# A change to a kernel

A Trainium2 kernel in raw Bass. Each change is traced through the code before it is run; then its result is given, and at the end why.

## The inputs

From the reference program:

~~~python
kernel_name = 'mk_prb_d1_jaxref_r4_8a2246'
~~~

The reference program's inputs, by name, type and shape:

~~~text
L0_attn_x: float32 [8, 1024, 256]
L0_attn_Wq: float32 [256, 256]
L0_attn_bq: float32 [256]
L0_attn_Wk: float32 [256, 256]
L0_attn_bk: float32 [256]
L0_attn_Wv: float32 [256, 256]
L0_attn_bv: float32 [256]
L0_attn_Wo: float32 [256, 256]
L0_attn_bo: float32 [256]
L0_attn_head_gates: float32 [16]
L0_attn_rel_bias: float32 [255, 16]
L0_ffn_k0: bool [512, 1024]
L0_ffn_k1: bool [1024, 1024]
L0_ffn_k2: bool [1024, 256]
L0_ffn_s0: float32 []
L0_ffn_s1: float32 []
L0_ffn_s2: float32 []
~~~

## The kernel

This version passes the check below. Parts that the changes do not touch are left out, as marked.

~~~python
from contextlib import ExitStack
import concourse.bass as bass
from concourse import mybir
F32 = mybir.dt.float32
BF16 = mybir.dt.bfloat16
U8 = mybir.dt.uint8
ALU = mybir.AluOpType
ACT = mybir.ActivationFunctionType
P = 128
H, D = 16, 16
TOPK = 32
MAXPOS = 128
EPS = 1e-5
NEG = -3.0e38
HQ = 4
PD = 32
BAND = 5
QROWS = 96
PAIRS = [(0, 0), (0, 1), (1, 0), (1, 1), (0, 2), (2, 0)]
def holder(tick):
    def hold(eng, sem, value):
        eng.wait_ge(sem, value)
        if not isinstance(value, int):
            eng.sem_inc(tick, 1)
    return hold
def attention_ffn_kernel(nc, x, Wq, bq, Wk, bk, Wv, bv, Wo, bo, gates, rel, k0, k1, k2, s0, s1, s2, out):
    B, T, C = x.shape
    F0, F1 = k0.shape[1], k1.shape[1]
    KB = T // P
    NCH = B * 2
    CH = T // 2
    CT = CH // P
    CK = C // P
    QUADS = H // HQ
    TILES = KB * HQ
    BW = BAND * P
    FV = T // 2 + 2 * P
    assert CK == 2 and H * D == C and F0 == 1024 and F1 == 1024
    fvec = nc.dram_tensor("fvec", [H, FV], F32).ap()
    toep = nc.dram_tensor("toep", [H, P, 3 * BW], BF16).ap()
    q_parts = nc.dram_tensor("q_parts", [B, 3, C, T], BF16).ap()
    k_parts = nc.dram_tensor("k_parts", [B, 3, C, T], BF16).ap()
    v_pad = nc.dram_tensor("v_pad", [B, P, H, KB, PD], F32).ap()
    far_q = nc.dram_tensor("far_q", [3, KB, H, T], BF16).ap()
    block_of_key = nc.dram_tensor("block_of_key", [KB, T], BF16).ap()
    resid = nc.dram_tensor("resid", [B, T, C], F32).ap()
    nc.disable_value_cache = True
    with ExitStack() as whole:
        def tensors(ctx):
            return (lambda n, s, d=F32: ctx.enter_context(nc.sbuf_tensor(n, s, d)),
                    lambda n, s, d=F32: ctx.enter_context(nc.psum_tensor(n, s, d)),
                    lambda n: ctx.enter_context(nc.semaphore(n)))
        sb, _, _ = tensors(whole)
        ident = sb("ident", [P, P])
        flip = sb("flip", [P, P], BF16)
        woT = sb("woT", [P, QUADS, C])
        with ExitStack() as early:
            sbe, _, _ = tensors(early)
            wT = sbe("wT", [P, 3, CK, C])
# ... lines 60 to 65 left out
            scales = sbe("scales", [P, 3])
            with ExitStack() as ctx:
                setup(nc, tensors(ctx), locals())
            with ExitStack() as ctx:
                project(nc, tensors(ctx), locals())
        with ExitStack() as ctx:
            attend(nc, tensors(ctx), locals())
def setup(nc, makers, g):
    sb, psum, sem = makers
# ... lines 75 to 79 left out
    C, T, KB, CK, QUADS, BW, FV = (g[n] for n in ("C", "T", "KB", "CK", "QUADS", "BW", "FV"))
    NR = 2 * MAXPOS - 1
# ... lines 82 to 99 left out
    ps_w = psum("ps_w", [P, 3, CK, C])
    ps_o = psum("ps_o", [P, QUADS, C])
    loaded = sem("loaded")
    rel_loaded = sem("rel_loaded")
# ... lines 104 to 115 left out
    LOADS = 15 * 16
    with nc.Block() as block:
        @block.sync
        def _(sp):
            with nc.allow_non_contiguous_dma("short vectors"):
                sp.dma_start(relT[:, :], rel.rearrange("r h -> h r")).then_inc(rel_loaded, 16)
                sp.dma_start(far[:, 0, :], rel[0, :].partition_broadcast(KB)).then_inc(rel_loaded, 16)
                sp.dma_start(far[:, 1, :], rel[NR - 1, :].partition_broadcast(KB)).then_inc(rel_loaded, 16)
                for n, w in enumerate((Wq, Wk, Wv, Wo)):
                    sp.dma_start(w_nat[:, n, :, :], w.rearrange("(o p) i -> p o i", p=P)).then_inc(loaded, 16)
                for dst, src in ((kb0, k0), (kb1, k1), (kb2, k2)):
                    sp.dma_start(dst[:, :, :], src.rearrange("(k p) n -> p k n", p=P)).then_inc(loaded, 16)
                for n, b in enumerate((bq, bk)):
                    sp.dma_start(bqk[:, n, :], b.rearrange("(m p) -> p m", p=P)).then_inc(loaded, 16)
                sp.dma_start(bvB[:, :], bv.partition_broadcast(P)).then_inc(loaded, 16)
                sp.dma_start(boB[:, :], bo.partition_broadcast(P)).then_inc(loaded, 16)
                sp.dma_start(gateB[:, :], gates.partition_broadcast(P)).then_inc(loaded, 16)
                for n, s in enumerate((s0, s1, s2)):
                    sp.dma_start(scales[:, n:n + 1], s.partition_broadcast(P)).then_inc(loaded, 16)
            sp.wait_ge(table_done, 1)
            sp.dma_start(fvec, fv[:, :]).then_inc(table_out, 16)
            sp.wait_ge(table_out, 16)
            for n in range(H // 4):
                if n:
                    sp.wait_ge(band_done, n)
                for h in range(4 * n, 4 * n + 4):
                    src = bass.AP(tensor=fvec.tensor, offset=h * FV, ap=[[1, P], [1, BW]])
                    sp.dma_start(t_f[:, h % 4, :], src).then_inc(band_in, 16)
                sp.wait_ge(band_done, n + 1)
                sp.dma_start(toep[4 * n:4 * n + 4].rearrange("h p c -> p h c"),
                             t_part[:, :, :, :].rearrange("p h s c -> p h (s c)")).then_inc(band_out, 16)
            sp.wait_ge(ident_done, 3)
            sp.dma_start(block_of_key, onehot[:, :, :].rearrange("r b c -> r (b c)")).then_inc(far_out, 16)
            for s in range(3):
                sp.wait_ge(far_done, s + 1)
                sp.dma_start(far_q[s], f_wide[:, :, :, :].rearrange("r h i c -> r h (i c)")).then_inc(far_out, 16)
            sp.wait_ge(far_out, 64)
            sp.wait_ge(band_out, 16 * (H // 4))
        @block.gpsimd
        def _(pool):
            def link(ins, count=[0]):
                count[0] += 1
                ins.then_inc(pool_step, 1)
                pool.wait_ge(pool_step, count[0])
            link(pool.memset(ident[:, :], 0.0))
            pool.affine_select(out=ident[:, :], in_=ident[:, :], compare_op=ALU.not_equal, fill=1.0,
                               base=0, pattern=[[-1, P]], channel_multiplier=1).then_inc(ident_done, 1)
            link(pool.memset(flip[:, :], 0.0))
            pool.affine_select(out=flip[:, :], in_=flip[:, :], compare_op=ALU.not_equal, fill=1.0,
                               base=1 - P, pattern=[[1, P]], channel_multiplier=1)
            link(pool.memset(onehot[:, :, :], 1.0))
            pool.affine_select(out=onehot[:, :, :], in_=onehot[:, :, :], compare_op=ALU.is_equal, fill=0.0,
                               base=0, pattern=[[-1, KB], [0, P]], channel_multiplier=1).then_inc(ident_done, 1)
            link(pool.memset(m_lo[:, :], 1.0))
            link(pool.memset(m_hi[:, :], 1.0))
            link(pool.affine_select(out=m_lo[:, :], in_=m_lo[:, :], compare_op=ALU.is_ge, fill=0.0,
                                    base=-4, pattern=[[1, KB]], channel_multiplier=-1))
            pool.affine_select(out=m_hi[:, :], in_=m_hi[:, :], compare_op=ALU.is_ge, fill=0.0,
                               base=-2, pattern=[[-1, KB]], channel_multiplier=1).then_inc(ident_done, 1)
        @block.vector
        def _(dve):
            def link(ins, count=[0]):
                count[0] += 1
                ins.then_inc(dve_step, 1)
                dve.wait_ge(dve_step, count[0])
            def parts(dst, src):
                link(dve.tensor_copy(dst(0), src))
                link(dve.tensor_tensor(src, src, dst(0), ALU.subtract))
                link(dve.tensor_copy(dst(1), src))
                link(dve.tensor_tensor(src, src, dst(1), ALU.subtract))
                return dve.tensor_copy(dst(2), src)
            dve.wait_ge(rel_loaded, 48)
            a = FV - 1 - P - 2 * NR
            dve.tensor_copy(fv[:, 0:a], relT[:, 0:1].broadcast_to([H, a]))
            dve.tensor_copy(fv[:, a:a + NR], relT[:, :])
            dve.tensor_copy(fv[:, a + NR:a + 2 * NR], relT[:, :])
            dve.tensor_copy(fv[:, a + 2 * NR:FV], relT[:, NR - 1:NR].broadcast_to([H, FV - a - 2 * NR]))\
               .then_inc(table_done, 1)
            dve.wait_ge(loaded, LOADS)
            link(dve.memset(wo_pad[:, :, :, :], 0.0))
            for o in range(CK):
                dve.tensor_tensor(wo_pad[:, o, :, 0:D], w_nat[:, 3, o, :].rearrange("p (h d) -> p h d", d=D),
                                  gateB[:, :].unsqueeze(2).broadcast_to([P, H, D]), ALU.mult)\
                   .then_inc(wo_ready, 1)
            dve.tensor_tensor(w0[:, :, :], kb0[:, 0:CK, :], kb0[:, CK:2 * CK, :], ALU.subtract)
            for dst, src in ((w1, kb1), (w2, kb2)):
                dve.tensor_scalar(dst[:, :, :], src[:, :, :], 2.0, -1.0, ALU.mult, ALU.add)
            dve.tensor_scalar(scales[:, 0:1], scales[:, 0:1], 4.0, None, ALU.mult)
            dve.tensor_scalar(scales[:, 1:2], scales[:, 1:2], 2.0, None, ALU.mult)
            dve.tensor_scalar(bqk[:, 0, :], bqk[:, 0, :], D ** -0.5, None, ALU.mult)
            for n in range(H // 4):
                dve.wait_ge(band_in, 64 * (n + 1))
                if n:
                    dve.wait_ge(band_out, 16 * n)
                parts(lambda s: t_part[:, :, s, :], t_f[:, :, :]).then_inc(band_done, 1)
            dve.wait_ge(ident_done, 3)
            lo = far[:, 0, :].unsqueeze(2).broadcast_to([KB, H, KB])
            hi = far[:, 1, :].unsqueeze(2).broadcast_to([KB, H, KB])
            link(dve.tensor_tensor(f_a[:, :, :], lo, m_lo[:, :].unsqueeze(1).broadcast_to([KB, H, KB]), ALU.mult))
            link(dve.tensor_tensor(f_b[:, :, :], hi, m_hi[:, :].unsqueeze(1).broadcast_to([KB, H, KB]), ALU.mult))
            link(dve.tensor_tensor(f_a[:, :, :], f_a[:, :, :], f_b[:, :, :], ALU.add))
            link(parts(lambda s: f_part[:, s, :, :], f_a[:, :, :]))
            for s in range(3):
                if s:
                    dve.wait_ge(far_out, 16 * (s + 1))
                dve.tensor_copy(f_wide[:, :, :, :],
                                f_part[:, s, :, :].unsqueeze(3).broadcast_to([KB, H, KB, P]))\
                   .then_inc(far_done, 1)
        @block.tensor
        def _(pe):
            pe.wait_ge(loaded, LOADS)
            pe.wait_ge(ident_done, 1)
            for w in range(3):
                for kk in range(CK):
                    for o in range(CK):
                        last = pe.transpose(ps_w[:, w, kk, o * P:(o + 1) * P],
                                            w_nat[:, w, o, kk * P:(kk + 1) * P], ident[:, :])
            last.then_inc(turned, 1)
            pe.wait_ge(wo_ready, CK)
            for q in range(QUADS):
                for o in range(CK):
                    last = pe.transpose(ps_o[:, q, o * P:(o + 1) * P],
                                        wo_pad[:, o, q * HQ:(q + 1) * HQ, :].rearrange("p h d -> p (h d)"),
                                        ident[:, :])
            last.then_inc(turned, 1)
        @block.scalar
        def _(act):
            act.wait_ge(turned, 1)
            for w in range(3):
                act.activation(wT[:, w, :, :], ps_w[:, w, :, :], ACT.Copy)
            act.wait_ge(turned, 2)
            for q in range(QUADS):
                act.activation(woT[:, q, :], ps_o[:, q, :], ACT.Copy)
def project(nc, makers, g):
    sb, psum, sem = makers
# ... lines 251 to 253 left out
    C, CK, CT, CH, NCH, F0, F1 = (g[n] for n in ("C", "CK", "CT", "CH", "NCH", "F0", "F1"))
    FK = F0 // P
    QK = 2 * CK
    WIDE = QK + 2 * FK
    SLIM = 2 * CT
# ... lines 259 to 295 left out
    hold = holder(sem("tick"))
    DVE_STEPS = CT + CT + 5 + 1
    def chunks(eng, body):
        body(0, True, False)
        with eng.Fori(1, NCH - 1) as c:
            body(c, False, False)
        body(NCH - 1, False, True)
    with nc.Block() as block:
        @block.sync
        def _(sp):
            def load_x(c):
                sp.dma_start(xt[:, :, :], x[c // 2].rearrange("(h t p) e -> h p t e", p=P, h=2)[c % 2])\
                  .then_inc(x_in, 16)
            def body(c, first, last):
                if not last:
                    sp.wait_ge(x_used, 2 * (c + 1))
                    load_x(c + 1)
                for n in range(QK):
                    sp.wait_ge(parts_ready, c * QK + n + 1)
                    dst = (q_parts if n < CK else k_parts)[c // 2].rearrange(
                        "s (m p) (h t) -> h m p s t", p=P, h=2)[c % 2, n % CK]
                    sp.dma_start(dst, part[:, n % 2, :, :]).then_inc(parts_out[n % 2], 16)
                sp.wait_ge(slim_taken, c * SLIM + CT)
                sp.dma_start(v_pad[c // 2].rearrange("p h (f k) d -> f p h (k d)", f=2)[c % 2],
                             vt[:, :, :, :].rearrange("p h k d -> p h (k d)")).then_inc(v_out, 16)
                sp.wait_ge(slim_taken, (c + 1) * SLIM)
                sp.dma_start(resid[c // 2].rearrange("(h t p) e -> h p t e", p=P, h=2)[c % 2], res[:, :, :])\
                  .then_inc(res_out, 16)
            load_x(0)
            chunks(sp, body)
            for n in range(2):
                sp.wait_ge(parts_out[n], 16 * NCH * QK // 2)
            sp.wait_ge(v_out, 16 * NCH)
            sp.wait_ge(res_out, 16 * NCH)
        @block.gpsimd
        def _(pool):
            pool.memset(vt[:, :, :, :], 0.0).then_inc(xbo_ready, 1)
            def add_bias(c):
                hold(pool, x_in, 16 * (c + 1))
                pool.tensor_tensor(xbo[:, :, :], xt[:, :, :],
                                   boB[:, :].unsqueeze(1).broadcast_to([P, CT, C]), ALU.add)\
                    .then_inc(xbo_ready, 1)
                hold(pool, xbo_ready, c + 2)
                pool.sem_inc(x_used, 1)
            def body(c, first, last):
                for n in range(QK):
                    hold(pool, wide_taken, c * WIDE + n + 1)
                    if not (first and n < 2):
                        hold(pool, parts_out[n % 2], 16 * (c * (QK // 2) + n // 2))
                    src, dst = piece[:, n % 2, :], part[:, n % 2, :, :]
                    steps = (c * QK + n) * 4
                    pool.tensor_copy(dst[:, 0, :], src).then_inc(pool_step, 1)
                    hold(pool, pool_step, steps + 1)
                    pool.tensor_tensor(src, src, dst[:, 0, :], ALU.subtract).then_inc(pool_step, 1)
                    hold(pool, pool_step, steps + 2)
                    pool.tensor_copy(dst[:, 1, :], src).then_inc(pool_step, 1)
                    hold(pool, pool_step, steps + 3)
                    pool.tensor_tensor(src, src, dst[:, 1, :], ALU.subtract).then_inc(pool_step, 1)
                    hold(pool, pool_step, steps + 4)
                    pool.tensor_copy(dst[:, 2, :], src).then_inc(parts_ready, 1)
                if not last:
                    hold(pool, slim_taken, (c + 1) * SLIM)
                    add_bias(c + 1)
            add_bias(0)
            chunks(pool, body)
        @block.vector
        def _(dve):
            def norm(c):
                base = c * DVE_STEPS
                hold(dve, x_in, 16 * (c + 1))
                for t in range(CT):
                    dve.bn_stats(stats[:, t, :], xt[:, t, :]).then_inc(dve_step, 1)
                hold(dve, dve_step, base + CT)
                for t in range(CT):
                    dve.bn_aggr(mv[:, t, :], stats[:, t, :]).then_inc(dve_step, 1)
                hold(dve, dve_step, base + 2 * CT)
                dve.tensor_scalar(var[:, :], mv[:, :, 1], EPS, None, ALU.add).then_inc(var_ready, 1)
                hold(dve, std_ready, c + 1)
                dve.reciprocal(rstd[:, :], std[:, :]).then_inc(dve_step, 1)
                hold(dve, dve_step, base + 2 * CT + 1)
                dve.tensor_tensor(newt[:, :], rstd[:, :], rstd[:, :], ALU.mult).then_inc(dve_step, 1)
                hold(dve, dve_step, base + 2 * CT + 2)
                dve.tensor_tensor(newt[:, :], newt[:, :], var[:, :], ALU.mult).then_inc(dve_step, 1)
                hold(dve, dve_step, base + 2 * CT + 3)
                dve.tensor_scalar(newt[:, :], newt[:, :], -0.5, 1.5, ALU.mult, ALU.add).then_inc(dve_step, 1)
                hold(dve, dve_step, base + 2 * CT + 4)
                dve.tensor_tensor(rstd[:, :], rstd[:, :], newt[:, :], ALU.mult).then_inc(dve_step, 1)
                hold(dve, dve_step, base + 2 * CT + 5)
                for t in range(CT):
                    last = dve.tensor_scalar(xn[:, t, :], xt[:, t, :], mv[:, t, 0:1], rstd[:, t:t + 1],
                                             ALU.subtract, ALU.mult)
                    if t == CT - 1:
                        last.then_inc(xn_ready, 1)
                hold(dve, xn_ready, c + 1)
                dve.sem_inc(x_used, 1)
                dve.sem_inc(dve_step, 1)
            def body(c, first, last):
                if not first:
                    hold(dve, v_out, 16 * c)
                for t in range(CT):
                    hold(dve, slim_ready, c * SLIM + t + 1)
                    dve.tensor_tensor(vt[:, :, t, 0:D],
                                      ps_slim[:, t % 2, 0:C].rearrange("p (h d) -> p h d", d=D),
                                      bvB[:, :].rearrange("p (h d) -> p h d", d=D), ALU.add)\
                       .then_inc(slim_taken, 1)
                if not last:
                    hold(dve, x_turned, c + 1)
                    norm(c + 1)
                hold(dve, xbo_ready, c + 2)
                if not first:
                    hold(dve, res_out, 16 * c)
                for t in range(CT):
                    hold(dve, slim_ready, c * SLIM + CT + t + 1)
                    dve.scalar_tensor_tensor(out=res[:, t, :], in0=ps_slim[:, t % 2, 0:C],
                                             scalar=scales[:, 2:3], in1=xbo[:, t, :],
                                             op0=ALU.mult, op1=ALU.add).then_inc(slim_taken, 1)
            norm(0)
            hold(dve, xbo_ready, 1)
            chunks(dve, body)
        @block.scalar
        def _(act):
            def root(c):
                act.wait_ge(var_ready, c + 1)
                act.activation(std[:, :], var[:, :], ACT.Sqrt).then_inc(std_ready, 1)
            def body(c, first, last):
                act.wait_ge(x_turned, c + 1)
                for kk in range(CK):
                    act.activation(xnT[:, kk, :], ps_x[:, kk, :], ACT.Copy).then_inc(xnT_ready, 1)
                for u in range(WIDE):
                    act.wait_ge(wide_ready, c * WIDE + u + 1)
                    src = ps_wide[:, u % 2, :]
                    if u < QK:
                        if not (first and u < 2):
                            act.wait_ge(parts_ready, c * QK + u - 1)
                        w, m = u // CK, u % CK
                        act.activation(piece[:, u % 2, :], src, ACT.Identity, bias=bqk[:, w, m:m + 1],
                                       scale=D ** -0.5 if w == 0 else 1.0).then_inc(wide_taken, 1)
                    else:
                        layer, m = (u - QK) // FK, (u - QK) % FK
                        dst = (h0, h1)[layer]
                        act.activation(dst[:, m, :], src, ACT.Relu, scale=scales[:, layer:layer + 1])\
                           .then_inc(wide_taken, 1)
                    if u == QK and not last:
                        root(c + 1)
            root(0)
            chunks(act, body)
        @block.tensor
        def _(pe):
            def body(c, first, last):
                pe.wait_ge(xn_ready, c + 1)
                if not first:
                    pe.wait_ge(xnT_ready, CK * c)
                for kk in range(CK):
                    for t in range(CT):
                        tr = pe.transpose(ps_x[:, kk, t * P:(t + 1) * P], xn[:, t, kk * P:(kk + 1) * P],
                                          ident[:, :])
                tr.then_inc(x_turned, 1)
                pe.wait_ge(xnT_ready, CK * (c + 1))
                def wide(u, k, lhs, rhs):
                    if not (first and u < 2):
                        pe.wait_ge(wide_taken, c * WIDE + u - 1)
                    for n in range(k):
                        mm = pe.matmul(ps_wide[:, u % 2, :], lhs(n), rhs(n), start=(n == 0), stop=(n == k - 1))
                    mm.then_inc(wide_ready, 1)
                def slim(u, k, lhs, rhs):
                    if not (first and u < 2):
                        pe.wait_ge(slim_taken, c * SLIM + u - 1)
                    for n in range(k):
                        mm = pe.matmul(ps_slim[:, u % 2, 0:C], lhs(n), rhs(n), start=(n == 0), stop=(n == k - 1))
                    mm.then_inc(slim_ready, 1)
                for u in range(QK):
                    w, m = u // CK, u % CK
                    wide(u, CK, lambda n: wT[:, w, n, m * P:(m + 1) * P], lambda n: xnT[:, n, :])
                for t in range(CT):
                    slim(t, CK, lambda n: xnT[:, n, t * P:(t + 1) * P], lambda n: wT[:, 2, n, :])
                for m in range(FK):
                    wide(QK + m, CK, lambda n: w0[:, n, m * P:(m + 1) * P], lambda n: xnT[:, n, :])
                pe.wait_ge(wide_taken, c * WIDE + QK + FK)
                for m in range(FK):
                    wide(QK + FK + m, FK, lambda n: w1[:, n, m * P:(m + 1) * P], lambda n: h0[:, n, :])
                pe.wait_ge(wide_taken, (c + 1) * WIDE)
                for t in range(CT):
                    slim(CT + t, FK, lambda n: h1[:, n, t * P:(t + 1) * P], lambda n: w2[:, n, :])
            chunks(pe, body)
def attend(nc, makers, g):
    sb, psum, sem = makers
    ident, flip, woT, out = (g[n] for n in ("ident", "flip", "woT", "out"))
    toep, q_parts, k_parts, v_pad, far_q, block_of_key, resid = (
        g[n] for n in ("toep", "q_parts", "k_parts", "v_pad", "far_q", "block_of_key", "resid"))
    B, T, C, KB, QUADS, TILES, BW = (g[n] for n in ("B", "T", "C", "KB", "QUADS", "TILES", "BW"))
    NQ = B * QUADS
    NT = NQ * TILES
    K_ROWS = QROWS + 3 * KB
    PV_LAG, OUT_LAG = 9, 11
    q_sb = sb("q_sb", [P, 2, HQ, T], BF16)
    k_sb = sb("k_sb", [P, 2, HQ, T], BF16)
    band = sb("band", [P, 2, HQ, 3, BW], BF16)
    v_sb = sb("v_sb", [P, HQ, KB, PD])
    s_sb = sb("s_sb", [P, 4, T])
    work = sb("work", [P, T])
    e_sb = sb("e_sb", [P, 4, T])
    pT = sb("pT", [P, 2, HQ, KB, P])
    top = sb("top", [P, 4, TOPK])
    neg_max = sb("neg_max", [P, 4])
    den = sb("den", [P, 2, HQ])
    rden = sb("rden", [P, 2, HQ])
    rwide = sb("rwide", [P, HQ, PD])
    oT = sb("oT", [P, P])
    rT = sb("rT", [P, P])
    attnT = sb("attnT", [P, 2, P])
    y = sb("y", [P, 2, C])
    acc = sb("acc", [P, 2, KB, C])
    ps_s = psum("ps_s", [P, 2, T])
    ps_t = psum("ps_t", [P, 2, 512])
    ps_o = psum("ps_o2", [P, 512])
    ps_y = psum("ps_y", [P, 512])
    qkt_in = [sem("qkt_in0"), sem("qkt_in1")]
    v_in = sem("v_in")
    once_in = sem("once_in")
    acc_in = sem("acc_in")
    out_sent = sem("out_sent")
    s_ready = sem("s_ready")
    s_taken = sem("s_taken")
    top_step = sem("top_step")
    max_ready = sem("max_ready")
    neg_ready = sem("neg_ready")
    e_ready = sem("e_ready")
    p_ready = sem("p_ready")
    p_turned = sem("p_turned")
    pT_ready = sem("pT_ready")
    rden_ready = sem("rden_ready")
    rwide_ready = sem("rwide_ready")
    pv_ready = sem("pv_ready")
    pv_taken = sem("pv_taken")
    attn_ready = sem("attn_ready")
    y_ready = sem("y_ready")
    y_taken = sem("y_taken")
    acc_ready = sem("acc_ready")
    hold = holder(sem("tick2"))
    QKT = 16 * (2 * len(PAIRS) + 2)
    def quads(eng, body, lag):
        for i in range(TILES):
            body(0, i, True)
        with eng.Fori(1, NQ) as q:
            for i in range(TILES):
                body(q, i, False)
        if lag:
            for i in range(lag):
                body(NQ, i, False)
    with nc.Block() as block:
        @block.sync
        def _(sp):
            def load_qkt(b, hq, slot):
                h = HQ * hq
                sem_ = qkt_in[slot]
                for r, (a, c) in enumerate(PAIRS):
                    for dst, src, s in ((q_sb, q_parts, a), (k_sb, k_parts, c)):
                        sp.dma_start(dst[D * r:D * (r + 1), slot, :, :],
                                     src[b, s, h * D:(h + HQ) * D, :].rearrange("(j d) t -> d j t", d=D))\
                          .then_inc(sem_, 16)
                sp.dma_start(q_sb[QROWS:K_ROWS, slot, :, :],
                             far_q[:, :, h:h + HQ, :].rearrange("s r j t -> (s r) j t")).then_inc(sem_, 16)
                sp.dma_start(band[:, slot, :, :, :].rearrange("p j s c -> p j (s c)"),
                             toep[h:h + HQ].rearrange("h p c -> p h c")).then_inc(sem_, 16)
            def load_v(b, hq):
                sp.dma_start(v_sb[:, :, :, :].rearrange("p j k d -> p (j k d)"),
                             v_pad[b, :, HQ * hq:HQ * (hq + 1)].rearrange("p j k d -> p (j k d)"))\
                  .then_inc(v_in, 16)
            def load_acc(b, slot):
                sp.dma_start(acc[:, slot, :, :], resid[b].rearrange("(t p) e -> p t e", p=P)).then_inc(acc_in, 16)
            def send(b, slot):
                sp.wait_ge(acc_ready, (b + 1) * QUADS * KB)
                sp.dma_start(out[b].rearrange("(t p) e -> p t e", p=P), acc[:, slot, :, :]).then_inc(out_sent, 16)
                sp.wait_ge(out_sent, 16 * (b + 1))
            for s in range(3):
                sp.dma_start(k_sb[QROWS + KB * s:QROWS + KB * (s + 1), :, :, :].rearrange("r a j t -> r (a j) t"),
                             block_of_key.unsqueeze(1).broadcast_to([KB, 2 * HQ, T])).then_inc(once_in, 16)
            load_qkt(0, 0, 0)
            load_v(0, 0)
            load_acc(0, 0)
            load_qkt(0, 1, 1)
            def batch(b, first, last):
                for hq in range(QUADS):
                    n = b * QUADS + hq
                    if not (first and hq == 0):
                        sp.wait_ge(pv_ready, n * KB)
                        load_v(b, hq)
                        if not (last and hq == QUADS - 1):
                            sp.wait_ge(s_ready, n * TILES)
                            nh = (hq + 1) % QUADS
                            load_qkt(b + (1 if nh == 0 else 0), nh, nh % 2)
                    if hq == 1:
                        if not first:
                            send(b - 1, (b + 1) % 2)
                        if not last:
                            load_acc(b + 1, (b + 1) % 2)
            batch(0, True, False)
            with sp.Fori(1, B - 1) as b:
                batch(b, False, False)
            batch(B - 1, False, True)
            send(B - 1, (B - 1) % 2)
        @block.tensor
        def _(pe):
            def scores(q, i):
                qi, j, slot = i // HQ, i % HQ, q % 2
                t = q * TILES + i
                ps = ps_s[:, i % 2, :]
                near = range(max(qi - 3, 0), min(qi + 2, KB))
                for half in range(2):
                    blocks = [k for k in near if k // 4 == half]
                    mm = pe.matmul(ps[:, half * 512:(half + 1) * 512],
                                   q_sb[0:K_ROWS, slot, j, qi * P:(qi + 1) * P],
                                   k_sb[0:K_ROWS, slot, j, half * 512:(half + 1) * 512],
                                   start=True, stop=not blocks)
                    for s in range(3 if blocks else 0):
                        c = (blocks[0] - qi + 3) * P
                        w = len(blocks) * P
                        mm = pe.matmul(ps[:, blocks[0] * P:blocks[0] * P + w], flip[:, :],
                                       band[:, slot, j, s, c:c + w], start=False, stop=(s == 2))
                mm.then_inc(s_ready, 1)
            def turn(t, i):
                for half in range(2):
                    if not (isinstance(t, int) and t == 0):
                        pe.wait_ge(pT_ready, 2 * t - 1 + half)
                    for k in range(4 * half, 4 * half + 4):
                        tr = pe.transpose(ps_t[:, half, (k % 4) * P:(k % 4 + 1) * P],
                                          e_sb[:, i % 4, k * P:(k + 1) * P], ident[:, :])
                    tr.then_inc(p_turned, 1)
            def body(q, i, first):
                t = q * TILES + i
                over = isinstance(q, int) and q == NQ
                if not over:
                    if i == 0:
                        if first:
                            pe.wait_ge(once_in, 48)
                        if isinstance(q, int):
                            pe.wait_ge(qkt_in[q % 2], QKT * (q // 2 + 1))
                        else:
                            pe.wait_ge(qkt_in[0], QKT * ((q + 2) // 2))
                            pe.wait_ge(qkt_in[1], QKT * ((q + 1) // 2))
                    if not (first and i < 2):
                        pe.wait_ge(s_taken, t - 1)
                    scores(q, i)
                if not (first and i < 4) and not (over and i >= 4):
                    pe.wait_ge(p_ready, t - 3)
                    turn(t - 4, i)
                if i % HQ == PV_LAG % HQ and not (first and i < PV_LAG) and not (over and i >= PV_LAG):
                    m = q * KB + (i - PV_LAG) // HQ
                    mp = ((i - PV_LAG) // HQ) % 2
                    if i == PV_LAG:
                        pe.wait_ge(v_in, 16 * (q + 1))
                    pe.wait_ge(pT_ready, 2 * HQ * (m + 1))
                    if not (first and i == PV_LAG):
                        pe.wait_ge(pv_taken, m)
                    for k in range(KB):
                        for j in range(HQ):
                            mm = pe.matmul(ps_o[PD * j:PD * (j + 1), 0:P], v_sb[:, j, k, :], pT[:, mp, j, k, :],
                                           start=(k == 0), stop=(k == KB - 1))
                    pe.wait_ge(rwide_ready, m + 1)
                    mm = pe.transpose(ps_o[:, P:2 * P], rwide[:, :, :].rearrange("p j d -> p (j d)"), ident[:, :])
                    mm.then_inc(pv_ready, 1)
                if i % HQ == OUT_LAG % HQ and not (first and i < OUT_LAG) and not (over and i >= OUT_LAG):
                    m = q * KB + (i - OUT_LAG) // HQ
                    mp = ((i - OUT_LAG) // HQ) % 2
                    hq = q % QUADS if i >= OUT_LAG else (q + QUADS - 1) % QUADS
                    pe.wait_ge(attn_ready, m + 1)
                    if not (first and i == OUT_LAG):
                        pe.wait_ge(y_taken, m)
                    pe.matmul(ps_y[:, 0:C], attnT[:, mp, :], woT[:, hq, :], start=True, stop=True)\
                      .then_inc(y_ready, 1)
            quads(pe, body, OUT_LAG)
        @block.scalar
        def _(act):
            def body(q, i, first):
                t = q * TILES + i
                over = isinstance(q, int) and q == NQ
                if not over:
                    act.wait_ge(s_ready, t + 1)
                    if not (first and i < 4):
                        act.wait_ge(p_ready, t - 3)
                    act.activation(s_sb[:, i % 4, :], ps_s[:, i % 2, :], ACT.Copy).then_inc(s_taken, 1)
                if not (first and i < 2) and not (over and i >= 2):
                    act.wait_ge(neg_ready, t - 1)
                    if not (first and i < 6):
                        act.wait_ge(p_turned, 2 * (t - 5))
                    act.activation(e_sb[:, (i - 2) % 4, :], s_sb[:, (i - 2) % 4, :], ACT.Exp,
                                   bias=neg_max[:, (i - 2) % 4:(i - 2) % 4 + 1]).then_inc(e_ready, 1)
                if not (first and i < 4) and not (over and i >= 4):
                    mp, j = ((i - 4) // HQ) % 2, i % HQ
                    if not (first and i < 12):
                        act.wait_ge(pv_ready, q * KB + (i - 12) // HQ + 1)
                    for half in range(2):
                        act.wait_ge(p_turned, 2 * (t - 4) + 1 + half)
                        act.activation(pT[:, mp, j, 4 * half:4 * half + 4, :], ps_t[:, half, :], ACT.Copy)\
                           .then_inc(pT_ready, 1)
                if i % HQ == (PV_LAG + 1) % HQ and not (first and i < PV_LAG + 1) and not (over and i > PV_LAG):
                    m = q * KB + (i - PV_LAG - 1) // HQ
                    act.wait_ge(pv_ready, m + 1)
                    if not (first and i == PV_LAG + 1):
                        act.wait_ge(attn_ready, m)
                    act.activation(oT[:, :], ps_o[:, 0:P], ACT.Copy)
                    act.activation(rT[:, :], ps_o[:, P:2 * P], ACT.Copy).then_inc(pv_taken, 1)
                if i % HQ == OUT_LAG % HQ and not (first and i < OUT_LAG + HQ):
                    m = q * KB + (i - OUT_LAG - HQ) // HQ
                    act.wait_ge(y_ready, m + 1)
                    if not (first and i < OUT_LAG + 3 * HQ):
                        act.wait_ge(acc_ready, m - 1)
                    act.activation(y[:, ((i - OUT_LAG - HQ) // HQ) % 2, :], ps_y[:, 0:C], ACT.Copy)\
                       .then_inc(y_taken, 1)
            quads(act, body, OUT_LAG + HQ)
        @block.gpsimd
        def _(pool):
            def body(q, i, first):
                t = q * TILES + i
                over = isinstance(q, int) and q == NQ
                if not over:
                    hold(pool, max_ready, t + 1)
                    if not (first and i < 4):
                        hold(pool, e_ready, t - 3)
                    pool.tensor_scalar(neg_max[:, i % 4:i % 4 + 1], top[:, i % 4, 0:1], -1.0, None, ALU.mult)\
                        .then_inc(neg_ready, 1)
                if i % HQ == 0 and not (first and i < HQ):
                    m = q * KB + i // HQ - 1
                    if not (over and i > 0):
                        hold(pool, rden_ready, m + 1)
                        if not (first and i < 2 * HQ):
                            hold(pool, pv_ready, m)
                        pool.tensor_copy(rwide[:, :, :],
                                         rden[:, (i // HQ - 1) % 2, :].unsqueeze(2).broadcast_to([P, HQ, PD]))\
                            .then_inc(rwide_ready, 1)
                if i % HQ == (PV_LAG + 1) % HQ and not (first and i < PV_LAG + 1) and not (over and i > PV_LAG):
                    m = q * KB + (i - PV_LAG - 1) // HQ
                    mp = ((i - PV_LAG - 1) // HQ) % 2
                    hold(pool, pv_taken, m + 1)
                    if not (first and i < PV_LAG + 1 + 2 * HQ):
                        hold(pool, y_ready, m - 1)
                    pool.tensor_tensor(attnT[:, mp, :], oT[:, :], rT[:, :], ALU.mult).then_inc(attn_ready, 1)
                if i % HQ == (OUT_LAG + 1) % HQ and not (first and i < OUT_LAG + 1 + HQ):
                    m = q * KB + (i - OUT_LAG - HQ - 1) // HQ
                    tile = (i - OUT_LAG - HQ - 1) // HQ
                    batch = (q // QUADS) if tile >= 0 else ((q + QUADS - 1) // QUADS - 1)
                    batch = (m // (KB * QUADS))
                    if tile % KB == 0:
                        hold(pool, acc_in, 16 * (batch + 1))
                    hold(pool, y_taken, m + 1)
                    a = acc[:, batch % 2, tile % KB, :]
                    pool.tensor_tensor(a, a, y[:, tile % 2, :], ALU.add).then_inc(acc_ready, 1)
            quads(pool, body, OUT_LAG + HQ)
        @block.vector
        def _(dve):
            STEPS = 6
            def body(q, i, first):
                t = q * TILES + i
                over = isinstance(q, int) and q == NQ
                s, w, tp = s_sb[:, i % 4, :], work[:, :], top[:, i % 4, :]
                hold(dve, s_taken, t + 1)
                if not (first and i < 4):
                    hold(dve, neg_ready, t - 3)
                dve.max(tp[:, 0:8], s).then_inc(max_ready, 1)
                hold(dve, max_ready, t + 1)
                for n in range(1, TOPK // 8):
                    dve.match_replace(w, tp[:, 8 * n - 8:8 * n], s if n == 1 else w, NEG).then_inc(top_step, 1)
                    dve.wait_ge(top_step, 2 * n - 1)
                    dve.max(tp[:, 8 * n:8 * n + 8], w).then_inc(top_step, 1)
                    dve.wait_ge(top_step, 2 * n)
                dve.wait_ge(e_ready, t + 1)
                dve.sem_inc(top_step, -STEPS)
                e = e_sb[:, i % 4, :]
                mp, j = (i // HQ) % 2, i % HQ
                dve.scalar_tensor_tensor(out=e, in0=s, scalar=tp[:, TOPK - 1:TOPK], in1=e, op0=ALU.is_ge,
                                         op1=ALU.mult, accum_out=den[:, mp, j:j + 1]).then_inc(p_ready, 1)
                if j == HQ - 1:
                    hold(dve, p_ready, t + 1)
                    if not (first and i < 3 * HQ):
                        hold(dve, rwide_ready, q * KB + i // HQ - 1)
                    dve.reciprocal(rden[:, mp, :], den[:, mp, :]).then_inc(rden_ready, 1)
            quads(dve, body, 0)
_INS = ["L0_attn_x", "L0_attn_Wq", "L0_attn_bq", "L0_attn_Wk", "L0_attn_bk", "L0_attn_Wv", "L0_attn_bv",
        "L0_attn_Wo", "L0_attn_bo", "L0_attn_head_gates", "L0_attn_rel_bias", "L0_ffn_k0", "L0_ffn_k1",
        "L0_ffn_k2", "L0_ffn_s0", "L0_ffn_s1", "L0_ffn_s2"]
def kernel(**inputs):
    import numpy as _np
    import concourse.bacc as _bacc
    from concourse import mybir as _mybir
    from concourse.bass_utils import run_bass_kernel_spmd as _run
    nc = _bacc.Bacc("TRN2", target_bir_lowering=False, num_devices=1)
    arrays, args = {}, []
    for name in _INS:
        a = _np.ascontiguousarray(inputs[name])
        a = a.reshape(a.shape or (1,))
        arrays[f"in_{name}_dram"] = a
        args.append(nc.dram_tensor(f"in_{name}_dram", a.shape, _mybir.dt.from_np(a.dtype), kind="ExternalInput").ap())
    out = nc.dram_tensor("out_0_dram", inputs["L0_attn_x"].shape, F32, kind="ExternalOutput").ap()
    attention_ffn_kernel(nc, *args, out)
    r = _run(nc, [arrays], core_ids=[0])
    return r.results[0]["out_0_dram"]
~~~

## The check

Each version is built for the chip and then run in the instruction-level simulator with its race detector on. The run must end, and the outputs must be finite and agree with the reference within bounds. A version can fail by a data race, a semaphore race, a deadlock, NaN or inf, wrong values, a read of memory that it has not written, or a refusal by the build. The simulator fills memory that was never written with NaN and refuses most reads of bytes that still belong to an earlier tile.

## Change 1, to the kernel above

~~~diff
--- before.py
+++ after.py
@@ -12,6 +12,7 @@
 MAXPOS = 128
 EPS = 1e-5
 NEG = -3.0e38
+CHUNKS = 18
 HQ = 4
 PD = 32
 BAND = 5
@@ -493,6 +494,12 @@
     v_sb = sb("v_sb", [P, HQ, KB, PD])
     s_sb = sb("s_sb", [P, 4, T])
     work = sb("work", [P, T])
+    cand = sb("cand", [P, 4, CHUNKS, 8])
+    rest = sb("rest", [P, CHUNKS * 8])
+    above = sb("above", [P, CHUNKS])
+    hides = sb("hides", [P, 2])
+    hidden_sb = sb("hidden_sb", [1, 4])
+    ones = sb("ones", [P, 1])
     e_sb = sb("e_sb", [P, 4, T])
     pT = sb("pT", [P, 2, HQ, KB, P])
     top = sb("top", [P, 4, TOPK])
@@ -517,6 +524,12 @@
     s_ready = sem("s_ready")
     s_taken = sem("s_taken")
     top_step = sem("top_step")
+    cand_ready = sem("cand_ready")
+    exact_step = sem("exact_step")
+    hides_ready = sem("hides_ready")
+    hidden_ready = sem("hidden_ready")
+    hidden_in = sem("hidden_in")
+    ones_ready = sem("ones_ready")
     max_ready = sem("max_ready")
     neg_ready = sem("neg_ready")
     e_ready = sem("e_ready")
@@ -636,6 +649,14 @@
                     if not (first and i < 2):
                         pe.wait_ge(s_taken, t - 1)
                     scores(q, i)
+                if not (first and i < 2) and not (over and i >= 2):
+                    if first and i == 2:
+                        pe.wait_ge(ones_ready, 1)
+                    pe.wait_ge(hides_ready, t - 1)
+                    if not (first and i < 3):
+                        pe.wait_ge(hidden_in, t - 2)
+                    pe.matmul(ps_y[0:1, C:C + 1], hides[:, i % 2:i % 2 + 1], ones[:, :],
+                              start=True, stop=True).then_inc(hidden_ready, 1)
                 if not (first and i < 4) and not (over and i >= 4):
                     pe.wait_ge(p_ready, t - 3)
                     turn(t - 4, i)
@@ -688,6 +709,10 @@
                         act.wait_ge(p_turned, 2 * (t - 4) + 1 + half)
                         act.activation(pT[:, mp, j, 4 * half:4 * half + 4, :], ps_t[:, half, :], ACT.Copy)\
                            .then_inc(pT_ready, 1)
+                if not (first and i < 2) and not (over and i >= 2):
+                    act.wait_ge(hidden_ready, t - 1)
+                    act.activation(hidden_sb[:, (i - 2) % 4:(i - 2) % 4 + 1], ps_y[0:1, C:C + 1], ACT.Copy)\
+                       .then_inc(hidden_in, 1)
                 if i % HQ == (PV_LAG + 1) % HQ and not (first and i < PV_LAG + 1) and not (over and i > PV_LAG):
                     m = q * KB + (i - PV_LAG - 1) // HQ
                     act.wait_ge(pv_ready, m + 1)
@@ -705,6 +730,7 @@
             quads(act, body, OUT_LAG + HQ)
         @block.gpsimd
         def _(pool):
+            pool.memset(ones[:, :], 1.0).then_inc(ones_ready, 1)
             def body(q, i, first):
                 t = q * TILES + i
                 over = isinstance(q, int) and q == NQ
@@ -743,33 +769,80 @@
             quads(pool, body, OUT_LAG + HQ)
         @block.vector
         def _(dve):
-            STEPS = 6
+            CHAIN = 2 * (TOPK // 8) - 1
+            def part_of(s, c):
+                n = (T // 4 - c + CHUNKS - 1) // CHUNKS
+                return bass.AP(tensor=s.tensor, offset=s.offset + 4 * c, ap=[s.ap[0], [4 * CHUNKS, n], [1, 4]])
+            def exact(i):
+                s, tp, w = s_sb[:, i % 4, :], top[:, i % 4, :], work[:, :]
+                for n in range(1, TOPK // 8):
+                    dve.match_replace(w, tp[:, 8 * n - 8:8 * n], s if n == 1 else w, NEG).then_inc(exact_step, 1)
+                    dve.wait_ge(exact_step, 2 * n - 1)
+                    dve.max(tp[:, 8 * n:8 * n + 8], w).then_inc(exact_step, 1)
+                    if n < TOPK // 8 - 1:
+                        dve.wait_ge(exact_step, 2 * n)
+                dve.wait_ge(exact_step, CHAIN - 1)
+                dve.sem_inc(exact_step, 1 - CHAIN)
             def body(q, i, first):
                 t = q * TILES + i
                 over = isinstance(q, int) and q == NQ
-                s, w, tp = s_sb[:, i % 4, :], work[:, :], top[:, i % 4, :]
-                hold(dve, s_taken, t + 1)
-                if not (first and i < 4):
-                    hold(dve, neg_ready, t - 3)
-                dve.max(tp[:, 0:8], s).then_inc(max_ready, 1)
-                hold(dve, max_ready, t + 1)
-                for n in range(1, TOPK // 8):
-                    dve.match_replace(w, tp[:, 8 * n - 8:8 * n], s if n == 1 else w, NEG).then_inc(top_step, 1)
-                    dve.wait_ge(top_step, 2 * n - 1)
-                    dve.max(tp[:, 8 * n:8 * n + 8], w).then_inc(top_step, 1)
-                    dve.wait_ge(top_step, 2 * n)
-                dve.wait_ge(e_ready, t + 1)
-                dve.sem_inc(top_step, -STEPS)
-                e = e_sb[:, i % 4, :]
-                mp, j = (i // HQ) % 2, i % HQ
-                dve.scalar_tensor_tensor(out=e, in0=s, scalar=tp[:, TOPK - 1:TOPK], in1=e, op0=ALU.is_ge,
-                                         op1=ALU.mult, accum_out=den[:, mp, j:j + 1]).then_inc(p_ready, 1)
-                if j == HQ - 1:
-                    hold(dve, p_ready, t + 1)
+                chunks = iter([] if over else range(CHUNKS))
+                picks = not (first and i < 1) and not (over and i >= 1)
+                masks = not (first and i < 2)
+                def fill(n):
+                    for _ in range(n):
+                        c = next(chunks, None)
+                        if c is not None:
+                            ins = dve.max(cand[:, i % 4, c, :], part_of(s_sb[:, i % 4, :], c))
+                            if c == 0 and picks:
+                                ins.then_inc(max_ready, 1)
+                            if c == CHUNKS - 1:
+                                ins.then_inc(cand_ready, 1)
+                if not over:
+                    hold(dve, s_taken, t + 1)
+                if picks:
+                    tp = top[:, (i - 1) % 4, :]
+                    src = cand[:, (i - 1) % 4, :, :].rearrange("p c e -> p (c e)")
+                    dve.wait_ge(cand_ready, 1)
+                    dve.sem_inc(cand_ready, -1)
+                    dve.max(tp[:, 0:8], src).then_inc(top_step, 1)
+                    if over:
+                        dve.wait_ge(top_step, 1)
+                        dve.sem_inc(max_ready, 1)
+                    fill(3)
+                    for n in range(1, TOPK // 8):
+                        dve.wait_ge(top_step, 2 * n - 1)
+                        dve.match_replace(rest[:, :], tp[:, 8 * n - 8:8 * n], src if n == 1 else rest[:, :], NEG)\
+                           .then_inc(top_step, 1)
+                        fill(3)
+                        dve.wait_ge(top_step, 2 * n)
+                        dve.max(tp[:, 8 * n:8 * n + 8], rest[:, :]).then_inc(top_step, 1)
+                        fill(3 if n < TOPK // 8 - 1 else 0)
+                fill(CHUNKS)
+                if masks:
+                    hold(dve, hidden_in, t - 1)
+                    hidden = dve.value_load(hidden_sb[0:1, (i - 2) % 4:(i - 2) % 4 + 1].bitcast(mybir.dt.int32))
+                    with dve.If(hidden != 0):
+                        exact(i - 2)
+                    hold(dve, e_ready, t - 1)
+                    e, s = e_sb[:, (i - 2) % 4, :], s_sb[:, (i - 2) % 4, :]
+                    mp, j = ((i - 2) // HQ) % 2, (i - 2) % HQ
+                    dve.scalar_tensor_tensor(out=e, in0=s, scalar=top[:, (i - 2) % 4, TOPK - 1:TOPK], in1=e,
+                                             op0=ALU.is_ge, op1=ALU.mult, accum_out=den[:, mp, j:j + 1])\
+                       .then_inc(p_ready, 1)
+                if picks:
+                    dve.wait_ge(top_step, CHAIN)
+                    dve.sem_inc(top_step, -CHAIN)
+                    dve.tensor_scalar(above[:, :], cand[:, (i - 1) % 4, :, 7], tp[:, TOPK - 1:TOPK], 0.0,
+                                      ALU.is_gt, ALU.add, accum_out=hides[:, (i - 1) % 2:(i - 1) % 2 + 1])\
+                       .then_inc(hides_ready, 1)
+                if masks and j == HQ - 1:
+                    m = q * KB + (i - 2) // HQ
+                    hold(dve, p_ready, t - 1)
                     if not (first and i < 3 * HQ):
-                        hold(dve, rwide_ready, q * KB + i // HQ - 1)
+                        hold(dve, rwide_ready, m - 1)
                     dve.reciprocal(rden[:, mp, :], den[:, mp, :]).then_inc(rden_ready, 1)
-            quads(dve, body, 0)
+            quads(dve, body, 2)
 _INS = ["L0_attn_x", "L0_attn_Wq", "L0_attn_bq", "L0_attn_Wk", "L0_attn_bk", "L0_attn_Wv", "L0_attn_bv",
         "L0_attn_Wo", "L0_attn_bo", "L0_attn_head_gates", "L0_attn_rel_bias", "L0_ffn_k0", "L0_ffn_k1",
         "L0_ffn_k2", "L0_ffn_s0", "L0_ffn_s1", "L0_ffn_s2"]
~~~

### Trace

1. Diff, in order.
 - `CHUNKS = 18` is added.
 - SBUF: `cand` [P,4,18,8], `rest` [P,144], `above` [P,18], `hides` [P,2], `hidden_sb` [1,4], `ones` [P,1].
 - Semaphores: `cand_ready`, `exact_step`, `hides_ready`, `hidden_ready`, `hidden_in`, `ones_ready`.
 - PE: each step adds a 1x1 matmul of `hides` by `ones` into `ps_y[0:1, C:C+1]`.
 - ACT: copies that element to `hidden_sb`, before the oT/rT and y copies.
 - Pool: one memset of `ones`.
 - DVE: body rewritten. Chunk maxima of tile t, top-32 of tile t-1, mask of tile t-2, a runtime branch to `exact`, lag 2. The hold on `neg_ready` and the self-hold on `max_ready` go.

2. Shapes. T = 1024, as the two 512-column halves and `k // 4` imply. `part_of` has T//4 = 256 groups of 4. c = 0: (256+17)//18 = 15 groups. c = 3: 15, last group 3+252 = 255. c = 4: 14. c = 17: 14, last group 251. The total is 4*15+14*14 = 256, so each element is covered once and inside the row. Each chunk has at least 56 elements, enough for 8 maxima. New SBUF is about 3.1 KB per partition beside roughly 160 KB, so space is no issue.

3. Is the selection exact? A chunk can hide a top-32 value only if its eighth value exceeds the candidate 32nd. `ALU.is_gt` on `cand[..., 7]` tests that, and equality leaves the 32nd value unchanged. The sum over chunks goes to `hides`, the matmul sums partitions, and fp32 bits read as int32 are nonzero exactly when the count is. `exact` starts from `tp[:, 0:8]`, which is right in either case, because no chunk can hide a top-8 value. Values hold.

4. `top_step`: max gives 1. n=1: wait 1, replace 2, wait 2, max 3. n=2: 4, 5. n=3: 6, 7. CHAIN = 7 is waited, then -7. `exact_step`: 1 to 6, wait 6, then `1 - CHAIN` = -6. `cand_ready`: c=17 raises it to 1; the next step waits 1 and subtracts 1 before its own c=17. Every decrement follows a wait that needs all the increments.

5. `max_ready` rides on chunk 0, one instruction after `dve.max(tp[:, 0:8], src)`. Is that top visible to the pool? The VectorE queue is strict FIFO in the Trainium skill's PSUM page, and the semaphore fires at the later instruction's completion. DVE step 0 has no pick, step 1 makes it 1, step t makes it t; pool step t-1 waits t. In the extra trip there are no chunks, so `wait_ge(top_step, 1)` precedes `sem_inc(max_ready, 1)`. The count ends at NT.

6. The removed `neg_ready` hold: DVE step t rewrites the top slot of tile t-5. Step t-1 held `e_ready` t-2, and that exp had waited for `neg_ready` of tile t-3, which is later than t-5. Closed by `hold(dve, e_ready, t - 1)`.

7. Other reuse. `s_sb` slot of tile t-4 is rewritten at ACT step t after `p_ready` t-3, which follows both chunk reads and `exact`. `hides[(t-1)%2]` was last read for tile t-3; DVE step t has already held `hidden_in` t-1. `hidden_sb` slots turn over after 4 tiles, behind that same `p_ready` wait. `rden`: i=5 and i=9 skip, i=13 has m=2 and waits `rwide_ready` 1, as slot 0 needs. In a later quad i=1 gives (-1)//4 = -1, j=3, mp=1: the preceding quad's last group.

8. Same-engine reads: the mask reads tp[31] after CHAIN was waited in the preceding step or after `exact_step` 6; `above` reads cand after `cand_ready` and tp after CHAIN. `ones` is guarded by `ones_ready` at i=2.

9. Deadlock? PE step t waits `hides_ready` t-1 (DVE step t-1), which needs `s_taken` t, `e_ready` t-2 and `hidden_in` t-2, all ACT step t-1. That needs PE step t-1 and pool step t-3. Pool step 4 waits `rden_ready` 1 from DVE step 5, which needs exp of tile 3, hence pool step 3. Pool step 4m+4 waits `pv_ready` m from PE step 4m+5, which needs DVE step 4m+4 and no later pool result. Tail: DVE extra steps 0 and 1 mask the last two tiles; PE and ACT deliver NT results through `over and i < 2`. No cycle.

10. The ps_y bank. It now has two uses, columns 0:256 and 256. ACT y copy at step s (s%4 = 3) against the hidden matmul of PE step s: ACT's preceding `wait_ge(hidden_ready, t - 1)` puts the copy after it. Against the PE step s+1 hidden matmul: PE step s waited `y_taken` m, met by exactly that y copy. Both ordered. The start flags clear bits only; neither use accumulates over instructions.

11. Hidden copy against the y matmul. For s = 15 and on, `y_taken` m comes from an ACT instruction after the hidden copy of step s. At the first, s = 11, `if not (first and i == OUT_LAG)` skips that wait. What remains includes `attn_ready` 1, from pool step 10 after ACT step 10, pT_ready 14, also ACT step 10, and `hidden_in` 9, ACT step 10's hidden copy. Pool step 10 first held `max_ready` 11, from DVE step 11, after ACT step 11's s copy. None covers ACT step 11's hidden copy. PE's y matmul to columns 0:256 and ACT's read of column 256 are therefore unordered once, in the same bank and quadrant 0.

12. Weight of that. No byte overlaps, so the values cannot be mixed in the byte sense; but the PSUM page says a different address in one bank and quadrant still collides. In time, ACT must first finish the pT copy that needs PE's second four transposes, then a 1-element copy, while PE goes from those transposes straight to y if `attn_ready` is already up. Overlap is possible if the pool is late, not certain.

13. Operands: the 1x1 fp32 matmul reads SBUF and writes PSUM partition 0; ACT reads PSUM and writes 4 bytes to SBUF; the pool touches SBUF only. `attention_ffn_kernel` is partly left out, but its printed allocations do not conflict.

14. Weighing. Selection, counters, slots and progress close. The single doubt is step 11's one-time bank pair, on disjoint bytes and separated by likely timing. The riskiest frequent access, the `ps_y[0:1, C:C+1]` write beside the y copy, is closed by `pe.wait_ge(y_taken, m)` and ACT's order. A pass is the likelier forecast, with a bank race as the alternative.

Verdict before the run: it passes the check (chance of passing: 66 in 100).

### Result

The version failed with a data race.

~~~text
PsumBankConflict: PSUM bank conflict (core 0): Activation READ(ps_y) and the earlier PE WRITE(ps_y) both use PSUM bank 7, partitions 0-31, and nothing orders them: the earlier instruction is PE instruction #2364 and engine Activation is only synchronized with PE instructions through #2363.
Prior Instruction I-2816 :  PE Matmult wait:S[attn_ready]>=1 out=[dt.float32@ps_y_set:[[512, 128], [1, 256]]] in=[dt.float32@woT_set:[[1024, 128], [1, 256]], dt.float32@attnT_set:[[256, 128], [1, 128]]] start_tensor_calc=True stop_tensor_calc=True tile_size=(128, 128) tile_position=(0, 0)  update:S[y_ready]++1
Current Instruction I-8600 : ACT Activation wait:S[hidden_ready]>=10 out=[dt.float32@hidden_sb_set+1:[[4, 1], [1, 1]]] in=[dt.float32@ps_y_set+256:[[512, 1], [1, 1]], 0, 1, 0] func=ActivationFunctionType.Copy  update:S[hidden_in]++1
~~~

## Trying a fix

Step 11 found this fault. `attn_ready` >= 1 marks its first y matmul (I-2816); `hidden_ready` >= 10 marks ACT step 11's column-256 copy (I-8600), both in bank 7, partitions 0-31. PE must wait for that copy, `hidden_in` 10; later y matmuls get this through `y_taken`.

~~~diff
--- before.py
+++ after.py
@@ -683,4 +683,6 @@
                     if not (first and i == OUT_LAG):
                         pe.wait_ge(y_taken, m)
+                    else:
+                        pe.wait_ge(hidden_in, t - 1)
                     pe.matmul(ps_y[:, 0:C], attnT[:, mp, :], woT[:, hq, :], start=True, stop=True)\
                       .then_inc(y_ready, 1)
~~~

At t = 11 the new wait asks for `hidden_in` 10, raised by exactly the copy in the message. That copy needs PE step 11's transposes and hidden matmul, both issued before the wait, and pool step 9, so no cycle appears. The extra trip keeps its old wait. What remains is a fault that the early stop hid, in the runtime branch or the loop's counts; a pass is likelier. Chance of passing: 77 in 100.

The patched version passed the check.

The run confirms that one wait, `pe.wait_ge(hidden_in, t - 1)` at the first y matmul, where the guard skips the `y_taken` wait, orders the pair on the simulator, with no deadlock or second fault behind it; the patched version was not run on a chip. It cures the fault and keeps the whole change. On that trip the wait also holds the PE instructions queued behind the y matmul until the hidden copy is done. No other printed place needs the wait.

## Why change 1 failed

The deciding rule, in the message and in the Trainium skill's PSUM page, is bank and 32-partition quadrant, not bytes. By that page two such accesses that overlap on a chip raise error 1004, and a colliding read can return wrong data, disjoint columns included. Overlap of this pair on a chip is not run. Before the change, the only `ps_y` reader was the y copy, which waited on `y_ready`.

The trace in hindsight. Step 11 had the pair and the missing wait. Step 12 went on to weigh the timing; the false step is 14, which forecast a pass because of "disjoint bytes" and "likely timing". The stated check runs a race detector, so an unordered pair in one bank and quadrant already decided the verdict, and step 12 had itself quoted the rule that a different address still collides.

One small miscount: step 2's "about 3.1 KB" is 2304 + 576 + 72 + 8 + 16 + 4 = 2980 bytes, with no effect on the verdict. The orders claimed in steps 6, 7, 9 and 10 hold on recount, and the patched version's pass agrees with them.

To carry over. When a change adds a second use to a PSUM bank, pair each new access with every access of another engine there, old or new, including the first trip where a guard such as `first and i == OUT_LAG` skips the wait. If nothing orders a pair of accesses by two engines in one bank and quadrant, forecast the conflict, whatever the columns or the likely timing.
